# A change to a kernel

A Trainium2 kernel in raw Bass. Each change is traced through the code before it is run; then its result is given, and at the end why.

## The inputs

The reference program's inputs, by name, type and shape:

~~~text
x: float32 [8, 128, 512]
ctx_4096: float32 [8, 128, 512]
mask_Bx1x4096_ff1: float32 [8, 1, 512]
L0_xattn_Wq: float32 [64, 128]
L0_xattn_bq: float32 [64]
L0_xattn_Wk: float32 [64, 128]
L0_xattn_bk: float32 [64]
L0_xattn_Wv: float32 [64, 128]
L0_xattn_bv: float32 [64]
L0_xattn_Wo: float32 [128, 64]
L0_xattn_bo: float32 [128]
L0_ffn_gate_w: float32 [16, 512]
L0_ffn_bias: float32 [16]
L0_ffn_Wg: float32 [16, 256, 512]
L0_ffn_Wu: float32 [16, 256, 512]
L0_ffn_Wd: float32 [16, 512, 256]
L0_ffn_Sg: float32 [256, 512]
L0_ffn_Su: float32 [256, 512]
L0_ffn_Sd: float32 [512, 256]
L1_xattn_Wq: float32 [512, 512]
L1_xattn_bq: float32 [512]
L1_xattn_Wk: float32 [512, 512]
L1_xattn_bk: float32 [512]
L1_ffn_W: float32 [512, 512]
L1_ffn_bias: float32 [512]
L1_ffn_calib_min: float32 [512]
L1_ffn_calib_max: float32 [512]
L2_xattn_Wq: float32 [512, 512]
L2_xattn_Wk: float32 [512, 128]
L2_xattn_Wv: float32 [512, 128]
L2_xattn_Wo: float32 [512, 512]
L2_ffn_A: float32 [8, 16, 512]
L2_ffn_B: float32 [8, 512, 16]
L2_ffn_Wr: float32 [8, 512]
L2_ffn_br: float32 [8]
L3_ffn_gate_w: float32 [512, 8]
L3_ffn_up_w: float32 [512, 1024]
L3_ffn_down_w: float32 [1024, 512]
L3_ffn_fc1_w: float32 [512, 256]
L3_ffn_fc2_w: float32 [256, 512]
L3_ffn_expert_w: float32 [256, 256]
L3_ffn_ln_gamma: float32 [512]
L3_ffn_ln_beta: float32 [512]
~~~

## The kernel

This version passes the check below. Parts that the changes do not touch are left out, as marked.

~~~python
import concourse.bass as bass
from concourse import mybir
from contextlib import ExitStack
F32 = mybir.dt.float32
F32R = mybir.dt.float32r
BF16 = mybir.dt.bfloat16
ALU = mybir.AluOpType
ACT = mybir.ActivationFunctionType
AX = mybir.AxisListType
P = 128
B = 8
D = 512
NC = D // P
T = B * P
# ... lines 15 to 18 left out
RAW = 2048
LN_EPS = 1e-5
class Core:
    def __init__(self, nc, ctx, dram):
        self.nc, self.ctx, self.dram, self.sems = nc, ctx, dram, []
# ... lines 24 to 29 left out
        self.rs = [ctx.enter_context(nc.sbuf_tensor(f"rstd_{i}", [P, B], F32)) for i in range(2)]
        self.next = 0
        self.raw = ctx.enter_context(nc.sbuf_tensor("raw", [P, 2, RAW], F32))
        self.upcoming = []
        self.psum = ctx.enter_context(nc.psum_tensor("banks", [P, 8, BANK], F32))
    def sem(self, name):
        self.sems.append(self.nc.alloc_semaphore(name=name))
        return self.sems[-1]
    def prefetch(self, sp, name, sources=None):
# ... lines 39 to 51 left out
        self.next = 1 - self.next
# ... lines 53 to 55 left out
def sbuf(nc, scope, name, shape, dt=F32):
    return scope.enter_context(nc.sbuf_tensor(name, shape, dt))
class Norm:
    def __init__(self, core, scope, name, stat=None, mv=None, rs=None):
        self.core = core
# ... lines 61 to 72 left out
    def scale(self, pool, b):
# ... lines 74 to 86 left out
    def dve(self, dve, b):
        self.stats(dve, b, self.core.x[:, b, :])
# ... lines 89 to 95 left out
def load_inputs_in(core, lay):
    nc = core.nc
    ahead = Ahead(core, lay, "in")
# ... lines 99 to 129 left out
class NormTurned:
    def __init__(self, core, scope, name, hi, lo, bank=0, rows=2):
        self.core, self.hi, self.lo, self.first_bank, self.rows = core, hi, lo, bank, rows
        self.xn = sbuf(core.nc, scope, f"{name}_turn_xn", [P, rows, D])
        self.xn_ready = core.sem(f"{name}_xn_ready")
        self.turned = core.sem(f"{name}_turned")
# ... lines 136 to 141 left out
    def act(self, act, batches=range(B)):
        for b in batches:
            act.wait_ge(self.turned, b + 1)
            act.copy(self.tile(self.hi, b), self.bank(b)).then_inc(self.hi_ready, 1)
# ... lines 146 to 154 left out
    def dve(self, dve, batches=range(B)):
        for b in batches:
            if b >= self.rows:
                dve.wait_ge(self.turned, b - self.rows + 1)
            dve.tensor_scalar(self.xn[:, b % self.rows, :], self.core.x[:, b, :], self.core.mean(b),
                              self.core.rstd(b), ALU.subtract, ALU.mult)\
               .then_inc(self.xn_ready, 1)
            if b >= 1:
                self.rest(dve, b - 1)
            if b == B - 1:
                self.rest(dve, b)
    def rest(self, dve, b):
# ... lines 167 to 169 left out
class Weights:
    def __init__(self, core, name, pieces):
        self.core, self.name, self.pieces, self.raw = core, name, pieces, core.raw
# ... lines 173 to 175 left out
    def load(self, sp):
        for i, (src, _, _) in enumerate(self.pieces):
            if i >= 2:
                sp.wait_ge(self.lo_ready, i - 1)
                sp.dma_start(self.raw[:, i % 2, 0:src.shape[1]], src).then_inc(self.loaded[i % 2], 16)
    def prefetch(self, sp, sources=None):
# ... lines 182 to 220 left out
C_SELQ, C_SELK, C_MASKC, C_MASKA, C_BO = 0, 1, 2, 3, 4
# ... lines 222 to 225 left out
def l0_attention(core):
    nc, dram, ps = core.nc, core.dram, core.psum
    scale = float(A0_DH) ** -0.5
    with ExitStack() as lay:
# ... lines 230 to 239 left out
        with ExitStack() as part:
# ... lines 241 to 243 left out
            xn = sbuf(nc, part, "a0_xn", [P, 2, D])
# ... lines 245 to 254 left out
            ahead = Ahead(core, part, "a0")
# ... lines 256 to 283 left out
            Q_BANK, K_BANK, V_BANK, M_BANK, S_BANK = 0, 1, 2, 3, 4
# ... lines 285 to 304 left out
            with nc.Block() as block:
# ... lines 306 to 346 left out
                def _(act):
                    act.wait_ge(cols_ready, 1)
                    def split(u):
# ... lines 350 to 353 left out
                        act.activation(q_lo[:, :], ps[:, Q_BANK, :], ACT.Identity,
                                       bias=cols[:, C_SBQ + g:C_SBQ + g + 1],
                                       scale=cols[:, C_SELQ:C_SELQ + 1]).then_inc(q_sel_ready, 1)
# ... lines 357 to 359 left out
                        act.activation(k_hi[:, u % 2, :], kf[:, u % 2, :], ACT.Copy,
                                       scale=cols[:, C_SELK:C_SELK + 1]).then_inc(k_sel_ready, 1)
# ... lines 362 to 368 left out
                    for s in range(STEPS + 1):
                        u = s // 2
                        if s < STEPS:
# ... lines 372 to 374 left out
                            act.activation(e[:, u % 2, 2 * (s % 2):2 * (s % 2) + 2, :], ps[:, s_banks(s), :],
                                           ACT.Exp, scale=scale).then_inc(exp_ready, 1)
# ... lines 377 to 387 left out
                def _(dve):
                    def normalise(b):
                        if b >= 2:
                            dve.wait_ge(proj_done, A0_GROUPS * (b - 1))
                        dve.tensor_scalar(xn[:, b % 2, :], core.x[:, b, :], core.mean(b),
                                          core.rstd(b), ALU.subtract, ALU.mult).then_inc(xn_ready, 1)
                    def stack(u):
# ... lines 395 to 402 left out
                        dve.scalar_tensor_tensor(out=kf[:, u % 2, :], in0=ps[:, K_BANK, :],
                                                 scalar=cols[:, C_BK + g:C_BK + g + 1],
                                                 in1=mask_of(b), op0=ALU.add,
                                                 op1=ALU.mult).then_inc(kf_ready, 1)
# ... lines 407 to 409 left out
                        dve.scalar_tensor_tensor(out=q[:, u % 2, :], in0=ps[:, Q_BANK, :],
                                                 scalar=cols[:, C_BQ + g:C_BQ + g + 1],
                                                 in1=q_lo[:, :].bitcast(F32), op0=ALU.add,
                                                 op1=ALU.subtract).then_inc(q_ready, 1)
# ... lines 414 to 425 left out
                    def divide(u):
# ... lines 427 to 430 left out
                        dve.tensor_tensor(
# ... lines 432 to 435 left out
                            ALU.mult).then_inc(on_ready, 1)
# ... lines 437 to 473 left out
                    for b in range(B):
                        dve.wait_ge(out_done, b + 1)
                        dve.scalar_tensor_tensor(out=tmp[:, b % 2, :], in0=ps[:, OUT_BANK + b % 2, :],
                                                 scalar=cols[:, C_BO:C_BO + 1], in1=out_mask[:, b, :],
                                                 op0=ALU.add, op1=ALU.mult).then_inc(tmp_ready, 1)
# ... lines 479 to 598 left out
F0_E, F0_TOPK, F0_I = 16, 4, 256
F0_ALL = F0_E + 1
F0_IC = F0_I // P
F0_HALF = T // 2
F0_GU = NC * 2 * F0_I
F0_JOBS = 2 * F0_IC
FIRST = 0
# ... lines 606 to 612 stand in the diff
        hi = sbuf(nc, lay, "f0_xn_hi", [P, NC, T], F32R)
        lo = sbuf(nc, lay, "f0_xn_lo", [P, NC, T], F32R)
        turned = NormTurned(core, lay, "f0", hi, lo, bank=4, rows=B)
        ahead = Ahead(core, lay, "f0")
# ... lines 617 to 624 left out
        slot_no, tile_no, expert_no, tokens_no, lower, row_no = (const[:, i:j] for i, j in zip(at, at[1:]))
        before_f = sbuf(nc, lay, "f0_before_f", [P, 2 * P])
        before = sbuf(nc, lay, "f0_before", [P, 2 * P], BF16)
        score = sbuf(nc, lay, "f0_score", [P, B, F0_E])
        top = sbuf(nc, lay, "f0_top", [P, B, 8])
# ... lines 630 to 632 left out
        weight = sbuf(nc, lay, "f0_weight", [P, B, F0_TOPK])
# ... lines 634 to 640 left out
        picked = sbuf(nc, lay, "f0_picked", [P, B, F0_TOPK, F0_E])
        slot = sbuf(nc, lay, "f0_slot", [P, F0_PICKS])
        slot_u = sbuf(nc, lay, "f0_slot_u", [P, F0_PICKS], mybir.dt.uint32)
        slot_tile = sbuf(nc, lay, "f0_slot_tile", [P, F0_PICKS], mybir.dt.uint32)
        slot_row = sbuf(nc, lay, "f0_slot_row", [P, F0_PICKS], mybir.dt.uint32)
        past = sbuf(nc, lay, "f0_past", [P, F0_TILES, F0_E])
        owner_f = sbuf(nc, lay, "f0_owner_f", [P, F0_TILES])
        owner = sbuf(nc, lay, "f0_owner", [P, F0_TILES], mybir.dt.uint32)
# ... lines 649 to 656 stand in the diff
        dn_hi = sbuf(nc, lay, "f0_dn_hi", [P, F0_IC, D], F32R)
        dn_lo = sbuf(nc, lay, "f0_dn_lo", [P, F0_IC, D], F32R)
        sil = sbuf(nc, lay, "f0_sil", [P, 2, F0_HALF])
        z = sbuf(nc, lay, "f0_z", [P, 2, F0_HALF])
        z_hi = sbuf(nc, lay, "f0_z_hi", [P, F0_IC, T], F32R)
# ... lines 662 to 677 stand in the diff
        before_ready = core.sem("f0_before_ready")
        logits_done = core.sem("f0_logits_done")
        logit_ready, logits_turned = core.sem("f0_logit_ready"), core.sem("f0_logits_turned")
# ... lines 681 to 683 left out
        owner_ready, sent_ready = core.sem("f0_owner_ready"), core.sem("f0_sent_ready")
        tokens_done, token_ready = core.sem("f0_tokens_done"), core.sem("f0_token_ready")
        gu_hi_ready, gu_lo_ready = core.sem("f0_gu_hi_ready"), core.sem("f0_gu_lo_ready")
        dn_hi_ready, dn_lo_ready = core.sem("f0_dn_hi_ready"), core.sem("f0_dn_lo_ready")
        gu_done = core.sem("f0_gu_done")
# ... lines 689 to 707 stand in the diff
        def job_place(j):
            half, ic = divmod(j, F0_IC)
            return ic, slice(half * F0_HALF, (half + 1) * F0_HALF)
        with nc.Block() as block:
            @block.sync
            def _(sp):
# ... lines 714 to 716 left out
                sp.dma_start(before_f[:, :], dram["f0_before"]).then_inc(loaded, 16)
                for b in range(B):
# ... lines 719 to 750 stand in the diff
                    ic, cols = job_place(j)
                    act.wait_ge(gu_done, j + 1)
# ... lines 753 to 756 left out
                    if j == 0:
                        act.copy(flat_dn(dn_hi), dn).then_inc(dn_hi_ready, 1)
                    act.wait_ge(z_ready, j + 1)
                    act.copy(z_hi[:, ic, cols], z[:, j % 2, :]).then_inc(z_hi_ready, 1)
                def tile_x(t):
                    act.wait_ge(t_turned, t + 1)
                    if t >= 2:
                        act.wait_ge(t_gu_done, t - 1)
# ... lines 765 to 774 stand in the diff
                    if t >= 2:
# ... lines 776 to 781 stand in the diff
                act.copy(gate_hi[:, :, :], gate[:, :, :]).then_inc(gate_hi_ready, 1)
                turned.act(act, range(2, B))
                for h in range(HALVES):
                    act.wait_ge(logits_done, h + 1)
                    act.copy(logit[:, h * HT:(h + 1) * HT], ps[0:F0_E, LOGITS - h, :]).then_inc(logit_ready, 1)
                job(0)
                act.wait_ge(logits_turned, 1)
                act.activation(score[:, :, :], ps[:, LOGITS, 0:B * F0_E].rearrange(
                    "p (b e) -> p b e", b=B), ACT.Sigmoid).then_inc(sigmoid_ready, 1)
                for j in range(1, F0_JOBS):
                    job(j)
                act.wait_ge(gu_lo_ready, 1)
# ... lines 794 to 806 stand in the diff
                pool.tensor_copy(before[:, :], before_f[:, :]).then_inc(before_ready, 1)
                pool.wait_ge(gu_hi_ready, 1)
                pool.tensor_tensor(flat(gu_lo), gu, flat(gu_hi).bitcast(F32), ALU.subtract).then_inc(gu_lo_ready, 1)
                for j in range(F0_JOBS):
                    ic, cols = job_place(j)
                    pool.wait_ge(z_hi_ready, j + 1)
                    pool.tensor_tensor(z_lo[:, ic, cols], z[:, j % 2, :], z_hi[:, ic, cols].bitcast(F32),
                                       ALU.subtract).then_inc(z_lo_ready, 1)
                    if j == 0:
                        pool.wait_ge(dn_hi_ready, 1)
                        pool.tensor_tensor(flat_dn(dn_lo), dn, flat_dn(dn_hi).bitcast(F32),
# ... lines 818 to 837 stand in the diff
                def gated(j):
                    dve.wait_ge(sil_ready, j + 1)
                    if j >= 2:
                        dve.wait_ge(z_lo_ready, j - 1)
                    dve.tensor_tensor(z[:, j % 2, :], sil[:, j % 2, :], ps[:, 2 * (j % 2) + 1, :],
                                      ALU.mult).then_inc(z_ready, 1)
                def add(b):
                    dve.wait_ge(y_done, b + 1)
                    dve.tensor_tensor(core.x[:, b, :], ps[:, Y_BANK + b % Y_BANKS, :], core.x[:, b, :],
                                      ALU.add).then_inc(y_added, 1)
                steps = 0
                def after(instruction):
                    nonlocal steps
                    steps += 1
                    instruction.then_inc(step, 1)
                    dve.wait_ge(step, steps)
                def choose():
# ... lines 855 to 857 left out
                    for b in range(B):
                        ins = dve.max(top[:, b, :], score[:, b, :])
                    after(ins)
                    for b in range(B):
                        ins = dve.max_index(top_at[:, b, :], top[:, b, :], score[:, b, :])
# ... lines 863 to 867 left out
                    with nc.allow_low_precision("a sum of zeros and at most one 1"):
                        dve.tensor_reduce(chosen[:, 0:B, :], pick[:, :, :, :].rearrange("p b k e -> p b e k"),
                                          AX.X, ALU.add).then_inc(chosen_ready, 1)
                def weigh():
                    after(dve.tensor_reduce(total[:, :], top[:, :, 0:F0_TOPK], AX.X, ALU.add))
                    after(dve.tensor_scalar(total[:, :], total[:, :], 1e-20, None, ALU.add))
# ... lines 874 to 879 stand in the diff
                    after(dve.tensor_tensor(more[:, :, :], count.unsqueeze(2).broadcast_to([P, F0_E, B]),
                                            tokens_no.unsqueeze(1).broadcast_to([P, F0_E, B]), ALU.is_gt))
                    after(dve.tensor_reduce(tiles[:, :], more[:, :, :], AX.X, ALU.add))
                    after(dve.tensor_tensor(earlier[:, :, :], lower.rearrange("p (e f) -> p e f", e=F0_E),
                                            tiles[:, :].unsqueeze(1).broadcast_to([P, F0_E, F0_E]), ALU.mult))
# ... lines 885 to 890 left out
                    dve.tensor_tensor(past[:, :, :], tile_no.unsqueeze(2).broadcast_to([P, F0_TILES, F0_E]),
                                      ends[:, :].unsqueeze(1).broadcast_to([P, F0_TILES, F0_E]), ALU.is_ge)
                    after(dve.tensor_tensor(picked[:, :, :, :], pick[:, :, :, :],
                                            place[:, :, :].unsqueeze(2).broadcast_to([P, B, F0_TOPK, F0_E]),
                                            ALU.mult))
                    dve.tensor_reduce(owner_f[:, :], past[:, :, :], AX.X, ALU.add)
                    after(dve.tensor_reduce(slot[:, :], picked[:, :, :, :].rearrange("p b k e -> p (b k) e"),
# ... lines 898 to 903 stand in the diff
                def send(b):
                    n = slice(b * F0_TOPK, (b + 1) * F0_TOPK)
                    dve.tensor_tensor(at_row[:, n, :], slot_row[:, n].unsqueeze(2).broadcast_to([P, F0_TOPK, P]),
                                      slot_no.unsqueeze(1).broadcast_to([P, F0_TOPK, P]), ALU.is_equal)
                    after(dve.tensor_tensor(
# ... lines 909 to 925 stand in the diff
                    dve.tensor_tensor(t_x_lo[:, t % 2, :, :],
                                      ps[:, X_BANK + t % 2, :].rearrange("p (c s) -> p c s", c=NC),
                                      t_x_hi[:, t % 2, :, :].bitcast(F32), ALU.subtract).then_inc(t_x_lo_ready, 1)
                def tile_z(t):
# ... lines 930 to 932 left out
                    dve.tensor_tensor(t_z[:, t % 2, :], t_sil[:, t % 2, :], ps[:, GU_BANK + t % 2, F0_I:],
                                      ALU.mult).then_inc(t_z_ready, 1)
                def tile_zt(t):
                    dve.wait_ge(t_z_turned, t + 1)
                    if t >= 2:
                        dve.wait_ge(t_y_done, t - 1)
# ... lines 939 to 949 stand in the diff
                                  ALU.subtract).then_inc(gate_lo_ready, 1)
                turned.dve(dve, range(HB, B))
# ... lines 952 to 958 left out
                gated(3)
                for b in range(B):
# ... lines 961 to 992 stand in the diff
                    ic, cols = job_place(j)
                    if j >= 2:
                        pe.wait_ge(z_ready, j - 1)
                    for n in range(2):
                        out = ps[:, 2 * (j % 2) + n, :]
                        w = slice(ic * P, (ic + 1) * P)
# ... lines 999 to 1002 left out
                def down():
                    pe.wait_ge(dn_lo_ready, 1)
                    for b in range(B):
                        if b % HB == 0:
                            pe.wait_ge(z_lo_ready, F0_IC * (b // HB + 1))
                        if b >= Y_BANKS:
                            pe.wait_ge(y_added, b - Y_BANKS + 1)
# ... lines 1010 to 1039 left out
                def tokens():
                    for n in range(F0_PICKS):
                        if n % F0_TOPK == 0:
                            pe.wait_ge(sent_ready, n // F0_TOPK + 1)
                        mm = pe.matmul(ps[:, PLACE_BANK, 0:2 * F0_TILES], at_row[:, n, :],
# ... lines 1045 to 1050 stand in the diff
                        pe.wait_ge(t_x_lo_ready, t - 1)
                    for c in range(NC):
                        mm = pe.transpose(ps[:, X_BANK + t % 2, c * P:(c + 1) * P],
                                          t_rows[:, t % F0_BUFS, c * P:(c + 1) * P], core.ident[:, :])
                    mm.then_inc(t_turned, 1)
                def tile_gu(t):
                    pe.wait_ge(t_gu_lo_ready, t + 1)
# ... lines 1058 to 1065 left out
                    mm.then_inc(t_gu_done, 1)
                def tile_turn_z(t):
                    pe.wait_ge(t_z_ready, t + 1)
                    if t >= 2:
                        pe.wait_ge(t_zt_ready, t - 1)
                    for c in range(F0_IC):
                        mm = pe.transpose(ps[:, ZT_BANK + t % 2, c * P:(c + 1) * P],
# ... lines 1073 to 1084 stand in the diff
                logits()
                pe.wait_ge(gu_lo_ready, 1)
                job(0)
                turn_logits()
                job(1)
                job(2)
                places()
                job(3)
# ... lines 1093 to 1098 stand in the diff
                    if t + 1 < F0_TILES:
                        tile_turn(t + 1)
                    if t >= 1:
                        tile_down(t - 1)
                    tile_turn_z(t)
                tile_down(F0_TILES - 1)
def chunked(w):
    return w.rearrange("p c n -> p (c n)")
def l1_attention(core):
    nc, dram, ps = core.nc, core.dram, core.psum
    scale = float(D) ** -0.5
    with ExitStack() as lay:
        hi = sbuf(nc, lay, "a1_xn_hi", [P, NC, T], F32R)
        lo = sbuf(nc, lay, "a1_xn_lo", [P, NC, T], F32R)
        turned = NormTurned(core, lay, "a1", hi, lo)
# ... lines 1114 to 1137 left out
        ahead = Ahead(core, lay, "a1")
# ... lines 1139 to 1147 left out
        S_BANK, T_BANK = 4, 5
        PER_HALF = 2 * NC
        with nc.Block() as block:
# ... lines 1151 to 1160 left out
            def _(act):
                def proj_hi(n):
# ... lines 1163 to 1166 left out
                    act.activation(kq_hi[which][:, m, :], ps[:, 2 + n % 2, :], ACT.Identity,
                                   bias=bias[:, which, m:m + 1], scale=1.0).then_inc(hi_ready, 1)
# ... lines 1169 to 1177 left out
                def attn_hi(half):
# ... lines 1179 to 1181 left out
                    act.copy(at_hi[:, :], ps[:, T_BANK, :]).then_inc(at_hi_ready, 1)
# ... lines 1183 to 1272 left out
            def _(dve):
                def proj_lo(n):
                    which, m = n % PER_HALF // NC, n % NC
                    dve.wait_ge(hi_ready, n + 1)
                    dve.scalar_tensor_tensor(out=kq_lo[which][:, m, :], in0=ps[:, 2 + n % 2, :],
                                             scalar=bias[:, which, m:m + 1],
                                             in1=kq_hi[which][:, m, :].bitcast(F32),
                                             op0=ALU.add, op1=ALU.subtract).then_inc(lo_ready, 1)
# ... lines 1281 to 1288 left out
                def attn_lo(half):
# ... lines 1290 to 1293 left out
                    dve.tensor_tensor(at_lo[:, :], ps[:, T_BANK, :], at_hi[:, :].bitcast(F32),
                                      ALU.subtract).then_inc(at_lo_ready, 1)
                def add(half):
                    dve.wait_ge(inv_ready, half + 1)
                    for i in range(HB):
                        b = half * HB + i
                        dve.wait_ge(y_done, b + 1)
                        dve.scalar_tensor_tensor(out=core.x[:, b, :], in0=ps[:, 6 + b % 2, :],
                                                 scalar=inv[:, b:b + 1], in1=core.x[:, b, :],
                                                 op0=ALU.mult, op1=ALU.add).then_inc(x_ready, 1)
# ... lines 1304 to 1324 left out
ROUND = 1.5 * 2.0 ** 23
def l1_ffn(core):
    nc, dram, ps = core.nc, core.dram, core.psum
    with ExitStack() as lay:
# ... lines 1329 to 1338 left out
        xn = sbuf(nc, lay, "f1_xn", [P, B, D])
# ... lines 1340 to 1351 left out
        ahead = Ahead(core, lay, "f1")
# ... lines 1353 to 1364 left out
        with nc.Block() as block:
# ... lines 1366 to 1425 left out
            def _(act):
                act.wait_ge(negmean_ready, 1)
                for b in range(B):
                    act.activation(xn[:, b, :], core.x[:, b, :], ACT.Identity, bias=negmean[:, b:b + 1],
                                   scale=1.0).then_inc(centred, 1)
# ... lines 1431 to 1448 left out
            def _(dve):
                steps = 0
                def after(instruction):
                    nonlocal steps
                    steps += 1
                    instruction.then_inc(step, 1)
                    dve.wait_ge(step, steps)
                dve.tensor_scalar(negmean[:, :], core.means(), -1.0, None, ALU.mult).then_inc(negmean_ready, 1)
                def weights():
# ... lines 1458 to 1460 left out
                    for m in range(NC):
                        ins = dve.tensor_scalar(wide[:, m, :], wide[:, m, :], rs[:, m:m + 1], None, ALU.mult)
                    ins.then_inc(wide_ready, 1)
                    after(dve.reciprocal(rs_inv[:, :], rs[:, :]))
                    for m in range(NC):
                        ins = dve.tensor_scalar(wr[:, m, :], w[:, m, :], rs_inv[:, m:m + 1], ROUND,
# ... lines 1467 to 1470 left out
                def clip(half):
                    for b in range(half * HB, (half + 1) * HB):
# ... lines 1473 to 1477 left out
                        ins = dve.tensor_reduce(mxm[:, b:b + 1], xn[:, b, :], AX.X, ALU.max)
# ... lines 1479 to 1548 left out
def l2_project(core, q_st, k_st, v):
    nc, dram, ps = core.nc, core.dram, core.psum
    with ExitStack() as part:
        hi = sbuf(nc, part, "a2_xn_hi", [P, NC, T], F32R)
        lo = sbuf(nc, part, "a2_xn_lo", [P, NC, T], F32R)
        turned = NormTurned(core, part, "a2", hi, lo)
# ... lines 1555 to 1586 left out
        def stack_tile(n, i):
            kind, half, m = jobs[n]
            rows = slice(half * HT, (half + 1) * HT)
            return k_st[:, i, rows] if kind == "k" else q_st[:, m * A2_REP + i, rows]
        with nc.Block() as block:
# ... lines 1592 to 1606 left out
            def _(act):
# ... lines 1608 to 1612 left out
                def stacks(n):
                    for i in (0, 2):
                        act.wait_ge(stack_done, 4 * n + i + 1)
                        if jobs[n][0] == "k":
                            ins = act.activation(stack_tile(n, i), ps[:, 4 + i, :], ACT.Identity,
                                                 bias=ones_row[:, 0:1], scale=1.0)
                        else:
                            ins = act.copy(stack_tile(n, i), ps[:, 4 + i, :])
# ... lines 1621 to 1640 left out
            def _(dve):
# ... lines 1642 to 1646 left out
                def stacks(n):
                    for i in (1, 3):
                        dve.wait_ge(stack_done, 4 * n + i + 1)
                        if jobs[n][0] == "k":
                            ins = dve.tensor_scalar(stack_tile(n, i), ps[:, 4 + i, :], ones_row[:, 0:1],
                                                    None, ALU.add)
                        else:
                            ins = dve.tensor_copy(stack_tile(n, i), ps[:, 4 + i, :])
# ... lines 1655 to 1722 left out
def l2_attend(core, q_st, k_st, v):
    nc, dram, ps = core.nc, core.dram, core.psum
    scale = float(A2_DH) ** -0.5
    with ExitStack() as part:
# ... lines 1727 to 1739 left out
        ahead = Ahead(core, part, "a2")
# ... lines 1741 to 1749 left out
        M_BANK, O_BANK, S_BANK, ON_BANK = 0, 2, 4, 3
# ... lines 1751 to 1935 left out
def l2_ffn(core):
    nc, dram, ps = core.nc, core.dram, core.psum
    with ExitStack() as lay:
        hi = sbuf(nc, lay, "f2_xn_hi", [P, NC, T], F32R)
        lo = sbuf(nc, lay, "f2_xn_lo", [P, NC, T], F32R)
        turned = NormTurned(core, lay, "f2", hi, lo)
# ... lines 1942 to 1948 left out
        weight = sbuf(nc, lay, "f2_weight", [P, B, F2_H])
# ... lines 1950 to 1957 left out
        ahead = Ahead(core, lay, "f2")
# ... lines 1959 to 1967 left out
        LOW_BANK, G_BANK, T_BANK, Y_BANK = 2, 4, 6, 0
# ... lines 1969 to 2047 left out
                def after(instruction):
                    nonlocal steps
                    steps += 1
                    instruction.then_inc(step, 1)
                    dve.wait_ge(step, steps)
# ... lines 2053 to 2087 left out
def l3_attention(core):
    nc, dram, ps = core.nc, core.dram, core.psum
    scale = float(P) ** -0.5
    with ExitStack() as lay:
# ... lines 2092 to 2101 left out
        xn = sbuf(nc, lay, "a3_xn", [P, 2, D])
# ... lines 2103 to 2111 left out
        ahead = Ahead(core, lay, "a3")
# ... lines 2113 to 2119 left out
        S_BANK, T_BANK, Y_BANK = 0, 2, 4
# ... lines 2121 to 2273 left out
def l3_ffn(core):
    nc, dram, ps = core.nc, core.dram, core.psum
    with ExitStack() as lay:
        hi = sbuf(nc, lay, "f3_xn_hi", [P, NC, T], F32R)
        lo = sbuf(nc, lay, "f3_xn_lo", [P, NC, T], F32R)
        turned = NormTurned(core, lay, "f3", hi, lo)
# ... lines 2280 to 2291 left out
        top = sbuf(nc, lay, "f3_top", [P, B, F3_E])
# ... lines 2293 to 2295 left out
        def piece(name, parts, a, b):
# ... lines 2297 to 2324 left out
        JOB_BANK, G_BANK, SIDE_BANK, MAIN_BANK = 2, 4, 5, 6
# ... lines 2326 to 2328 left out
        with nc.Block() as block:
# ... lines 2330 to 2360 left out
            def _(act):
                def evacuate(n):
                    half, kind, m = jobs[n]
# ... lines 2364 to 2407 left out
            def _(dve):
                def evacuate(n):
                    half, kind, m = jobs[n]
# ... lines 2411 to 2420 left out
                def add_side(b):
# ... lines 2422 to 2430 left out
                    dve.tensor_scalar(both[:, b % 2, :], both[:, b % 2, :], norm.mean(b), norm.rstd(b),
                                      ALU.subtract, ALU.mult).then_inc(unit_ready, 1)
# ... lines 2433 to 2436 left out
                def routing():
                    dve.wait_ge(logits_turned, 1)
                    for b in range(B):
                        ins = dve.max(top[:, b, :], ps[:, G_BANK, b * F3_E:(b + 1) * F3_E])
                    ins.then_inc(top_ready, 1)
# ... lines 2442 to 2459 left out
            def _(pe):
                def product(n):
                    half, kind, m = jobs[n]
# ... lines 2463 to 2550 left out
        np.arange(P, dtype=f32), np.arange(F0_TILES, dtype=f32), np.arange(F0_E, dtype=f32),
# ... lines 2552 to 2598 left out
        core = Core(nc, ctx, dram)
        loads = first_loads(dram)
        core.upcoming = loads[LAYERS[0]]
# ... lines 2602 to 2641 left out
def kernel(**inputs):
    import concourse.bacc as bacc
    from concourse.bass_utils import run_bass_kernel_spmd
    nc = bacc.Bacc("TRN2", target_bir_lowering=False, num_devices=1)
    arrays = {f"in_{k}": v for k, v in laid_out(inputs).items()}
    dram = {k[3:]: nc.dram_tensor(k, v.shape, mybir.dt.from_np(v.dtype), kind="ExternalInput").ap()
# ... lines 2648 to 2653 stand in the diff
~~~

## The check

Each version is built for the chip and then run in the instruction-level simulator with its race detector on. The run must end, and the outputs must be finite and agree with the reference within bounds. A version can fail by a data race, a semaphore race, a deadlock, NaN or inf, wrong values, a read of memory that it has not written, or a refusal by the build. The simulator fills memory that was never written with NaN and refuses most reads of bytes that still belong to an earlier tile.

## Change 1, to the kernel above

~~~diff
--- before.py
+++ after.py
@@ -606,7 +606,8 @@
 F0_PICKS = B * F0_TOPK
 F0_TILES = (T * F0_TOPK + F0_E * (P - 1)) // P
 F0_BUFS = 3
-F0_GATHERS = 8
+F0_W_BUFS = 2
+F0_PIECES = 3
 def l0_ffn(core):
     nc, dram, ps = core.nc, core.dram, core.psum
     with ExitStack() as lay:
@@ -649,8 +650,17 @@
         at_row = sbuf(nc, lay, "f0_at_row", [P, F0_PICKS, P], BF16)
         at_tile = sbuf(nc, lay, "f0_at_tile", [P, F0_PICKS, F0_TILES], BF16)
         sent = sbuf(nc, lay, "f0_sent", [P, F0_PICKS, 2, F0_TILES], BF16)
+        sent_weight = sbuf(nc, lay, "f0_sent_weight", [P, F0_PICKS, F0_PIECES, F0_TILES], BF16)
+        fresh = sbuf(nc, lay, "f0_fresh", [P, F0_TILES], mybir.dt.uint32)
+        piece = sbuf(nc, lay, "f0_weight_piece", [P, F0_PIECES, F0_PICKS], BF16)
+        rest = sbuf(nc, lay, "f0_weight_rest", [P, F0_PIECES, F0_PICKS])
+        below = sbuf(nc, lay, "f0_below", [P, F0_TILES])
+        empty = sbuf(nc, lay, "f0_empty", [P, F0_TILES])
         token_row = sbuf(nc, lay, "f0_token_row", [P, F0_TILES])
+        token_f = sbuf(nc, lay, "f0_token_f", [P, F0_TILES])
         token = sbuf(nc, lay, "f0_token", [P, F0_TILES], mybir.dt.uint32)
+        target = sbuf(nc, lay, "f0_target", [P, F0_TILES], mybir.dt.uint32)
+        slot_weight = sbuf(nc, lay, "f0_slot_weight", [P, F0_TILES])
         gu, dn = core.raw[:, 0, :], core.raw[:, 1, 0:F0_IC * D]
         gu_hi = sbuf(nc, lay, "f0_gu_hi", [P, NC, 2, F0_I], F32R)
         gu_lo = sbuf(nc, lay, "f0_gu_lo", [P, NC, 2, F0_I], F32R)
@@ -662,16 +672,15 @@
         z_lo = sbuf(nc, lay, "f0_z_lo", [P, F0_IC, T], F32R)
         def flat(w):
             return w[:, :, :, :].rearrange("p c g i -> p (c g i)")
-        t_gu = sbuf(nc, lay, "f0_t_gu", [P, F0_BUFS, NC, 2 * F0_I])
-        t_dn = sbuf(nc, lay, "f0_t_dn", [P, F0_BUFS, F0_IC, D])
+        t_gu = sbuf(nc, lay, "f0_t_gu", [P, F0_W_BUFS, NC, 2 * F0_I])
+        t_dn = sbuf(nc, lay, "f0_t_dn", [P, F0_W_BUFS, F0_IC, D])
         t_rows = sbuf(nc, lay, "f0_t_rows", [P, F0_BUFS, D])
+        t_y = turned.xn[:, 0:F0_BUFS, :]
         t_gu_hi = [flat(gu_hi), hi[:, 0:2, :].rearrange("p c t -> p (c t)")]
         t_gu_lo = [flat(gu_lo), lo[:, 0:2, :].rearrange("p c t -> p (c t)")]
         t_x_hi, t_x_lo = (part[:, 2, :].rearrange("p (i c s) -> p i c s", i=2, c=NC) for part in (hi, lo))
-        t_y = core.raw[:, 1, 0:F0_BUFS * D].rearrange("p (i n) -> p i n", i=F0_BUFS)
         t_sil, t_z = sil[:, :, 0:F0_I], z[:, :, 0:F0_I]
         t_zt = z[:, :, F0_I:].rearrange("p i (c s) -> p i c s", c=F0_IC)
-        gathered = turned.xn
         loaded = core.sem("f0_gate_loaded")
         rows_stored = core.sem("f0_rows_stored")
         gate_hi_ready, gate_lo_ready = core.sem("f0_gate_hi_ready"), core.sem("f0_gate_lo_ready")
@@ -689,19 +698,20 @@
         sil_ready, z_ready = core.sem("f0_sil_ready"), core.sem("f0_z_ready")
         z_hi_ready, z_lo_ready = core.sem("f0_z_hi_ready"), core.sem("f0_z_lo_ready")
         y_done, y_added = core.sem("f0_y_done"), core.sem("f0_y_added")
-        t_gu_loaded = [core.sem(f"f0_t_gu_loaded_{i}") for i in range(F0_BUFS)]
-        t_dn_loaded = [core.sem(f"f0_t_dn_loaded_{i}") for i in range(F0_BUFS)]
+        target_ready, weights_sent = core.sem("f0_target_ready"), core.sem("f0_weights_sent")
+        slot_weights_done, slot_weight_ready = core.sem("f0_slot_weights_done"), core.sem("f0_slot_weight_ready")
+        sum_stored, sum_loaded = core.sem("f0_sum_stored"), [core.sem(f"f0_sum_loaded_{b}") for b in range(B)]
+        t_added = core.sem("f0_t_added")
+        t_gu_loaded = [core.sem(f"f0_t_gu_loaded_{i}") for i in range(F0_W_BUFS)]
+        t_dn_loaded = [core.sem(f"f0_t_dn_loaded_{i}") for i in range(F0_W_BUFS)]
         t_rows_loaded = [core.sem(f"f0_t_rows_loaded_{i}") for i in range(F0_BUFS)]
-        t_stored = [core.sem(f"f0_t_stored_{i}") for i in range(F0_BUFS)]
         t_turned = core.sem("f0_t_turned")
         t_x_hi_ready, t_x_lo_ready = core.sem("f0_t_x_hi_ready"), core.sem("f0_t_x_lo_ready")
         t_gu_hi_ready, t_gu_lo_ready = core.sem("f0_t_gu_hi_ready"), core.sem("f0_t_gu_lo_ready")
         t_gu_done, t_sil_ready, t_z_ready = (core.sem(f"f0_t_{n}") for n in ("gu_done", "sil_ready", "z_ready"))
         t_z_turned, t_zt_ready = core.sem("f0_t_z_turned"), core.sem("f0_t_zt_ready")
         t_y_done, t_y_ready = core.sem("f0_t_y_done"), core.sem("f0_t_y_ready")
-        g_loaded = [core.sem(f"f0_g_loaded_{i}") for i in range(F0_GATHERS)]
-        g_added = core.sem("f0_g_added")
-        Y_BANK, Y_BANKS, PLACE_BANK, LOGITS = 4, 2, 6, 7
+        Y_BANK, Y_BANKS, PLACE_BANK, LOGITS, WEIGHT_BANK = 4, 2, 6, 7, 7
         X_BANK, GU_BANK, ZT_BANK, TY_BANK = 0, 2, 4, 6
         def flat_dn(w):
             return w[:, :, :].rearrange("p c n -> p (c n)")
@@ -719,32 +729,42 @@
                     sp.wait_ge(turned.xn_ready, b + 1)
                     sp.dma_start(dram["f0_xn_rows"][b * P:(b + 1) * P, :], turned.xn[:, b, :])\
                       .then_inc(rows_stored, 16)
-                def load(t):
-                    i = t % F0_BUFS
+                def load_gu(t):
+                    i = t % F0_W_BUFS
                     e = sp.value_load(owner[0:1, t:t + 1], min_val=1, max_val=F0_E)
-                    if t >= F0_BUFS:
-                        sp.wait_ge(t_gu_lo_ready, t - F0_BUFS + 1)
+                    new = sp.value_load(fresh[0:1, t:t + 1], min_val=0, max_val=1)
+                    if t >= F0_W_BUFS:
+                        sp.wait_ge(t_gu_lo_ready, t - F0_W_BUFS + 1)
                     sp.dma_start(t_gu[:, i, :, :].rearrange("p c n -> p (c n)"),
-                                 dram["f0_gu"][bass.ds(e, 1)].rearrange("e p n -> p (e n)"))\
+                                 dram["f0_gu"][bass.ds(e, 1)].rearrange("e p n -> p (e n)"), cond=new)\
                       .then_inc(t_gu_loaded[i], 16)
-                    if t >= F0_BUFS:
-                        sp.wait_ge(t_y_done, t - F0_BUFS + 1)
+                def load_dn(t):
+                    i = t % F0_W_BUFS
+                    e = sp.value_load(owner[0:1, t:t + 1], min_val=1, max_val=F0_E)
+                    new = sp.value_load(fresh[0:1, t:t + 1], min_val=0, max_val=1)
+                    if t >= F0_W_BUFS:
+                        sp.wait_ge(t_y_done, t - F0_W_BUFS + 1)
                     sp.dma_start(t_dn[:, i, :, :].rearrange("p c n -> p (c n)"),
-                                 dram["f0_dn"][bass.ds(e, 1)].rearrange("e p n -> p (e n)"))\
+                                 dram["f0_dn"][bass.ds(e, 1)].rearrange("e p n -> p (e n)"), cond=new)\
                       .then_inc(t_dn_loaded[i], 16)
-                sp.wait_ge(owner_ready, 1)
-                for t in range(F0_BUFS):
-                    load(t)
+                sp.wait_ge(owner_ready, 3)
+                load_gu(0)
+                load_gu(1)
+                load_dn(0)
+                load_dn(1)
+                for b in range(B):
+                    sp.wait_ge(y_added, b + 1)
+                    sp.dma_start(dram["f0_sum"][b * P:(b + 1) * P, :], core.x[:, b, :]).then_inc(sum_stored, 16)
+                sp.dma_start(dram["f0_sum"][T:T + P, :], core.x[:, 0, :]).then_inc(sum_stored, 16)
                 for t in range(F0_TILES):
-                    if t + F0_BUFS < F0_TILES:
-                        load(t + F0_BUFS)
-                    sp.wait_ge(t_y_ready, t + 1)
-                    sp.dma_start(dram["f0_y_rows"][t * P:(t + 1) * P, :], t_y[:, t % F0_BUFS, :])\
-                      .then_inc(t_stored[t % F0_BUFS], 16)
-                sp.wait_ge(t_gu_done, F0_TILES)
-                for i in range(F0_BUFS):
-                    sp.wait_ge(t_stored[i], 16 * len(range(i, F0_TILES, F0_BUFS)))
+                    if t + 2 < F0_TILES:
+                        load_gu(t + 2)
+                    if t >= 1 and t + 1 < F0_TILES:
+                        load_dn(t + 1)
                 core.prefetch(sp, "f0")
+                sp.wait_ge(t_added, 16 * F0_TILES)
+                for b in range(B):
+                    sp.dma_start(core.x[:, b, :], dram["f0_sum"][b * P:(b + 1) * P, :]).then_inc(sum_loaded[b], 16)
             @block.scalar
             def _(act):
                 def job(j):
@@ -765,10 +785,10 @@
                     act.copy(t_x_hi[:, t % 2, :, :], ps[:, X_BANK + t % 2, :].rearrange("p (c s) -> p c s", c=NC))\
                        .then_inc(t_x_hi_ready, 1)
                 def tile_gu_hi(t):
-                    act.wait_ge(t_gu_loaded[t % F0_BUFS], 16 * (t // F0_BUFS + 1))
+                    act.wait_ge(t_gu_loaded[t % F0_W_BUFS], 16 * (t // F0_W_BUFS + 1))
                     if t >= 2:
                         act.wait_ge(t_gu_done, t - 1)
-                    act.copy(t_gu_hi[t % 2], t_gu[:, t % F0_BUFS, :, :].rearrange("p c n -> p (c n)"))\
+                    act.copy(t_gu_hi[t % 2], t_gu[:, t % F0_W_BUFS, :, :].rearrange("p c n -> p (c n)"))\
                        .then_inc(t_gu_hi_ready, 1)
                 def tile_silu(t):
                     act.wait_ge(t_gu_done, t + 1)
@@ -776,6 +796,12 @@
                         act.wait_ge(t_z_ready, t - 1)
                     act.activation(t_sil[:, t % 2, :], ps[:, GU_BANK + t % 2, 0:F0_I], ACT.Silu)\
                        .then_inc(t_sil_ready, 1)
+                def tile_y(t):
+                    act.wait_ge(t_y_done, t + 1)
+                    if t >= F0_BUFS:
+                        act.wait_ge(t_added, 16 * (t - F0_BUFS + 1))
+                    act.activation(t_y[:, t % F0_BUFS, :], ps[:, TY_BANK + t % 2, :], ACT.Copy,
+                                   scale=slot_weight[:, t:t + 1]).then_inc(t_y_ready, 1)
                 turned.act(act, range(0, 2))
                 act.copy(flat(gu_hi), gu).then_inc(gu_hi_ready, 1)
                 act.wait_ge(loaded, 64)
@@ -794,13 +820,18 @@
                 act.wait_ge(z_lo_ready, F0_JOBS)
                 act.wait_ge(gu_done, F0_JOBS)
                 tile_gu_hi(0)
+                tile_gu_hi(1)
                 tile_x(0)
+                act.wait_ge(slot_weight_ready, 1)
                 for t in range(F0_TILES):
-                    if t + 1 < F0_TILES:
-                        tile_gu_hi(t + 1)
                     tile_silu(t)
                     if t + 1 < F0_TILES:
                         tile_x(t + 1)
+                    if t + 2 < F0_TILES:
+                        tile_gu_hi(t + 2)
+                    if t >= 1:
+                        tile_y(t - 1)
+                tile_y(F0_TILES - 1)
             @block.gpsimd
             def _(pool):
                 pool.wait_ge(loaded, 64)
@@ -818,20 +849,31 @@
                                            ALU.subtract).then_inc(dn_lo_ready, 1)
                 pool.wait_ge(rows_stored, 16 * B)
                 pool.wait_ge(token_ready, 1)
-                for t in range(F0_TILES):
+                def gather(t):
                     if t >= F0_BUFS:
                         pool.wait_ge(t_turned, t - F0_BUFS + 1)
                     pool.indirect_dma_start(t_rows[:, t % F0_BUFS, :], None, dram["f0_xn_rows"],
                                             bass.IndirectOffsetOnAxis(ap=token[:, t:t + 1], axis=0))\
                         .then_inc(t_rows_loaded[t % F0_BUFS], 16)
-                for i in range(F0_BUFS):
-                    pool.wait_ge(t_stored[i], 16 * len(range(i, F0_TILES, F0_BUFS)))
-                for n in range(F0_PICKS):
-                    if n >= F0_GATHERS:
-                        pool.wait_ge(g_added, n - F0_GATHERS + 1)
-                    pool.indirect_dma_start(gathered[:, n % F0_GATHERS, :], None, dram["f0_y_rows"],
-                                            bass.IndirectOffsetOnAxis(ap=slot_u[:, n:n + 1], axis=0))\
-                        .then_inc(g_loaded[n % F0_GATHERS], 16)
+                def scatter(t):
+                    pool.wait_ge(t_y_ready, t + 1)
+                    if t:
+                        pool.wait_ge(t_added, 16 * t)
+                    pool.indirect_dma_start(dram["f0_sum"],
+                                            bass.IndirectOffsetOnAxis(ap=target[:, t:t + 1], axis=0),
+                                            t_y[:, t % F0_BUFS, :], None, compute_op=ALU.add)\
+                        .then_inc(t_added, 16)
+                for t in range(F0_BUFS):
+                    gather(t)
+                pool.wait_ge(sum_stored, 16 * (B + 1))
+                pool.wait_ge(target_ready, 1)
+                for t in range(F0_TILES):
+                    if t + F0_BUFS < F0_TILES:
+                        gather(t + F0_BUFS)
+                    if t >= 2:
+                        scatter(t - 2)
+                scatter(F0_TILES - 2)
+                scatter(F0_TILES - 1)
                 ahead.pool(pool)
             @block.vector
             def _(dve):
@@ -874,6 +916,13 @@
                     after(dve.reciprocal(total[:, :], total[:, :]))
                     after(dve.tensor_tensor(weight[:, :, :], top[:, :, 0:F0_TOPK],
                                             total[:, :].unsqueeze(2).broadcast_to([P, B, F0_TOPK]), ALU.mult))
+                    left = weight[:, :, :].rearrange("p b k -> p (b k)")
+                    for i in range(F0_PIECES):
+                        with nc.allow_low_precision("the rest goes to the next piece"):
+                            after(dve.tensor_copy(piece[:, i, :], left))
+                        if i + 1 < F0_PIECES:
+                            after(dve.tensor_tensor(rest[:, i, :], left, piece[:, i, :], ALU.subtract))
+                            left = rest[:, i, :]
                 def put():
                     dve.wait_ge(placed, 1)
                     count = ps[:, PLACE_BANK, B * F0_E:(B + 1) * F0_E]
@@ -898,6 +947,10 @@
                                             AX.X, ALU.add))
                     dve.tensor_scalar(owner[:, :], owner_f[:, :], 1.0, float(F0_E), ALU.add, ALU.min)\
                        .then_inc(owner_ready, 1)
+                    dve.memset(fresh[:, 0:F0_W_BUFS], 1).then_inc(owner_ready, 1)
+                    dve.wait_ge(owner_ready, 2)
+                    dve.tensor_tensor(fresh[:, F0_W_BUFS:], owner[:, F0_W_BUFS:],
+                                      owner[:, 0:F0_TILES - F0_W_BUFS], ALU.not_equal).then_inc(owner_ready, 1)
                     after(dve.tensor_copy(slot_u[:, :], slot[:, :]))
                     dve.tensor_scalar(slot_tile[:, :], slot_u[:, :], 7, None, ALU.logical_shift_right)
                     after(dve.tensor_scalar(slot_row[:, :], slot_u[:, :], P - 1, None, ALU.bitwise_and))
@@ -909,17 +962,35 @@
                         at_tile[:, n, :], slot_tile[:, n].unsqueeze(2).broadcast_to([P, F0_TOPK, F0_TILES]),
                         tile_no.unsqueeze(1).broadcast_to([P, F0_TOPK, F0_TILES]), ALU.is_equal))
                     dve.tensor_scalar(sent[:, n, 0, :], at_tile[:, n, :], row_no, None, ALU.mult)
-                    dve.tensor_scalar(sent[:, n, 1, :], at_tile[:, n, :], float(b), None, ALU.mult)\
+                    dve.tensor_scalar(sent[:, n, 1, :], at_tile[:, n, :], float(b - B), None, ALU.mult)\
                        .then_inc(sent_ready, 1)
+                def send_weights(b):
+                    n = slice(b * F0_TOPK, (b + 1) * F0_TOPK)
+                    for i in range(F0_PIECES):
+                        ins = dve.tensor_tensor(sent_weight[:, n, i, :], at_tile[:, n, :],
+                                                piece[:, i, n].unsqueeze(2).broadcast_to([P, F0_TOPK, F0_TILES]),
+                                                ALU.mult)
+                    ins.then_inc(weights_sent, 1)
                 def tokens():
                     dve.wait_ge(tokens_done, 1)
                     after(dve.tensor_copy(token_row[:, :], ps[:, PLACE_BANK, 0:F0_TILES]))
-                    dve.scalar_tensor_tensor(out=token[:, :], in0=ps[:, PLACE_BANK, F0_TILES:2 * F0_TILES],
-                                             scalar=float(P), in1=token_row[:, :], op0=ALU.mult, op1=ALU.add)\
-                       .then_inc(token_ready, 1)
+                    after(dve.scalar_tensor_tensor(out=token_f[:, :], in0=ps[:, PLACE_BANK, F0_TILES:2 * F0_TILES],
+                                                   scalar=float(P), in1=token_row[:, :], op0=ALU.mult, op1=ALU.add))
+                    after(dve.tensor_scalar(below[:, :], token_f[:, :], 0.0, float(T), ALU.is_lt, ALU.mult))
+                    dve.tensor_tensor(token[:, :], token_f[:, :], below[:, :], ALU.add).then_inc(token_ready, 1)
+                    after(dve.tensor_scalar(empty[:, :], token_f[:, :], 0.0, row_no, ALU.is_ge, ALU.mult))
+                    dve.scalar_tensor_tensor(out=target[:, :], in0=token_f[:, :], scalar=float(T), in1=empty[:, :],
+                                             op0=ALU.add, op1=ALU.add).then_inc(target_ready, 1)
+                def slot_weights():
+                    dve.wait_ge(slot_weights_done, 1)
+                    w = [ps[:, WEIGHT_BANK, i * F0_TILES:(i + 1) * F0_TILES] for i in range(F0_PIECES)]
+                    after(dve.tensor_copy(slot_weight[:, :], w[2]))
+                    after(dve.tensor_tensor(slot_weight[:, :], w[1], slot_weight[:, :], ALU.add))
+                    dve.tensor_tensor(slot_weight[:, :], w[0], slot_weight[:, :], ALU.add)\
+                       .then_inc(slot_weight_ready, 1)
                 def tile_gu_lo(t):
                     dve.wait_ge(t_gu_hi_ready, t + 1)
-                    dve.tensor_tensor(t_gu_lo[t % 2], t_gu[:, t % F0_BUFS, :, :].rearrange("p c n -> p (c n)"),
+                    dve.tensor_tensor(t_gu_lo[t % 2], t_gu[:, t % F0_W_BUFS, :, :].rearrange("p c n -> p (c n)"),
                                       t_gu_hi[t % 2].bitcast(F32), ALU.subtract).then_inc(t_gu_lo_ready, 1)
                 def tile_x_lo(t):
                     dve.wait_ge(t_x_hi_ready, t + 1)
@@ -939,11 +1010,6 @@
                     dve.tensor_copy(t_zt[:, t % 2, :, :],
                                     ps[:, ZT_BANK + t % 2, 0:F0_I].rearrange("p (c s) -> p c s", c=F0_IC))\
                        .then_inc(t_zt_ready, 1)
-                def tile_y(t):
-                    dve.wait_ge(t_y_done, t + 1)
-                    if t >= F0_BUFS:
-                        dve.wait_ge(t_stored[t % F0_BUFS], 16 * (t // F0_BUFS))
-                    dve.tensor_copy(t_y[:, t % F0_BUFS, :], ps[:, TY_BANK + t % 2, :]).then_inc(t_y_ready, 1)
                 turned.dve(dve, range(0, HB))
                 dve.wait_ge(gate_hi_ready, 1)
                 dve.tensor_tensor(gate_lo[:, :, :], gate[:, :, :], gate_hi[:, :, :].bitcast(F32),
@@ -961,32 +1027,24 @@
                     send(b)
                     add(b)
                 tokens()
+                for b in range(B):
+                    send_weights(b)
                 dve.wait_ge(z_lo_ready, F0_JOBS)
                 dve.wait_ge(dn_lo_ready, 1)
                 tile_gu_lo(0)
+                tile_gu_lo(1)
+                slot_weights()
                 tile_x_lo(0)
                 for t in range(F0_TILES):
-                    if t + 1 < F0_TILES:
-                        tile_gu_lo(t + 1)
                     tile_z(t)
                     if t + 1 < F0_TILES:
                         tile_x_lo(t + 1)
-                    if t >= 1:
-                        tile_y(t - 1)
                     tile_zt(t)
-                tile_y(F0_TILES - 1)
-                dve.wait_ge(y_added, B)
-                for n in range(F0_PICKS):
-                    b, k = divmod(n, F0_TOPK)
-                    dve.wait_ge(g_loaded[n % F0_GATHERS], 16 * (n // F0_GATHERS + 1))
-                    if k:
-                        dve.wait_ge(g_added, n)
-                    dve.scalar_tensor_tensor(out=core.x[:, b, :], in0=gathered[:, n % F0_GATHERS, :],
-                                             scalar=weight[:, b, k:k + 1], in1=core.x[:, b, :],
-                                             op0=ALU.mult, op1=ALU.add).then_inc(g_added, 1)
-                    if k == F0_TOPK - 1:
-                        dve.wait_ge(g_added, n + 1)
-                        ahead.dve(dve, b)
+                    if t + 2 < F0_TILES:
+                        tile_gu_lo(t + 2)
+                for b in range(B):
+                    dve.wait_ge(sum_loaded[b], 16)
+                    ahead.dve(dve, b)
             @block.tensor
             def _(pe):
                 def job(j):
@@ -1045,6 +1103,14 @@
                                        sent[:, n, :, :].rearrange("p i t -> p (i t)"),
                                        start=n == 0, stop=n == F0_PICKS - 1)
                     mm.then_inc(tokens_done, 1)
+                def slot_weights():
+                    for n in range(F0_PICKS):
+                        if n % F0_TOPK == 0:
+                            pe.wait_ge(weights_sent, n // F0_TOPK + 1)
+                        mm = pe.matmul(ps[:, WEIGHT_BANK, 0:F0_PIECES * F0_TILES], at_row[:, n, :],
+                                       sent_weight[:, n, :, :].rearrange("p i t -> p (i t)"),
+                                       start=n == 0, stop=n == F0_PICKS - 1)
+                    mm.then_inc(slot_weights_done, 1)
                 def tile_turn(t):
                     pe.wait_ge(t_rows_loaded[t % F0_BUFS], 16 * (t // F0_BUFS + 1))
                     if t >= 2:
@@ -1073,12 +1139,12 @@
                                           t_z[:, t % 2, c * P:(c + 1) * P], core.ident[:, :])
                     mm.then_inc(t_z_turned, 1)
                 def tile_down(t):
-                    pe.wait_ge(t_dn_loaded[t % F0_BUFS], 16 * (t // F0_BUFS + 1))
+                    pe.wait_ge(t_dn_loaded[t % F0_W_BUFS], 16 * (t // F0_W_BUFS + 1))
                     pe.wait_ge(t_zt_ready, t + 1)
                     if t >= 2:
                         pe.wait_ge(t_y_ready, t - 1)
                     for c in range(F0_IC):
-                        mm = pe.matmul(ps[:, TY_BANK + t % 2, :], t_zt[:, t % 2, c, :], t_dn[:, t % F0_BUFS, c, :],
+                        mm = pe.matmul(ps[:, TY_BANK + t % 2, :], t_zt[:, t % 2, c, :], t_dn[:, t % F0_W_BUFS, c, :],
                                        start=c == 0, stop=c == F0_IC - 1)
                     mm.then_inc(t_y_done, 1)
                 turned.pe(pe)
@@ -1093,6 +1159,7 @@
                 down()
                 tokens()
                 pe.wait_ge(y_added, B)
+                slot_weights()
                 tile_turn(0)
                 for t in range(F0_TILES):
                     tile_gu(t)
@@ -2648,6 +2715,6 @@
             for k, v in arrays.items()}
     dram["out"] = nc.dram_tensor("out", (B, P, D), F32, kind="ExternalOutput").ap()
     dram["f0_xn_rows"] = nc.dram_tensor("f0_xn_rows", (T, D), F32, kind="Internal").ap()
-    dram["f0_y_rows"] = nc.dram_tensor("f0_y_rows", (F0_TILES * P, D), F32, kind="Internal").ap()
+    dram["f0_sum"] = nc.dram_tensor("f0_sum", (T + P, D), F32, kind="Internal").ap()
     build(nc, dram)
     return run_bass_kernel_spmd(nc, [arrays], core_ids=[0]).results[0]["out"]
~~~

### Trace

1. The diff in order.
 - Constants: `F0_GATHERS` goes; `F0_W_BUFS = 2` and `F0_PIECES = 3` come.
 - Buffers: adds `sent_weight`, `fresh`, `piece`, `rest`, `below`, `empty`, `token_f`, `target`, `slot_weight`. `t_gu` and `t_dn` go from 3 to 2 slots. `t_y` moves from `core.raw` to `turned.xn[:, 0:3, :]`.
 - Semaphores: the `t_stored`, `g_*` sets go; weight, sum and `t_added` ones come. `WEIGHT_BANK = 7`.
 - SP: conditional weight loads, stores of x to `f0_sum`, final loads back into x.
 - ACT: takes `tile_y` with scaling; `tile_gu_hi` runs two ahead.
 - Pool: accumulating scatter replaces the second gather.
 - DVE: bf16 pieces of the weights, `fresh`, token offset by `-B`, `target`, `slot_weights`.
 - PE: `slot_weights` into bank 7; two-slot `t_dn`.
 - DRAM: `f0_sum` of (T + P, D).

2. Space and semaphores. `F0_TILES` = (4096 + 16·127)//128 = 47 and `F0_PICKS` = 32. Added bytes per partition: `sent_weight` 32·3·47·2 = 9024, `piece` 192, `rest` 384, six [P, 47] tensors of 188 bytes = 1128; total 10,728. Freed: 8192 from `t_gu`, 4096 from `t_dn`. The space falls. Semaphores: 5 + 8 + 1 = 14 added; 2 + 3 + 8 + 1 = 14 removed.

3. Token arithmetic. `float(b - B)` runs from -8 to -1, exact in BF16. An occupied slot gets 128·(b-8)+row, between -1024 and -1; an empty slot gets 0. `below` is 1024 when negative, so `token` is the true row, or 0 for an empty slot. `empty` is `row_no` when the value is ≥ 0, so `target` is the token, or 1024 + partition. The largest is 1151, and `f0_sum` has 1152 rows. Every dependent pair has an `after` between; `token` and `target` have their own increments.

4. Can one scatter repeat an index? The Trainium skill's DMA page states that duplicate indices in one scatter lose additions. A tile belongs to one expert and the four picks of a token are distinct experts, so its tokens are distinct; the empty slots go to distinct rows 1024 + p. Between scatters, `pool.wait_ge(t_added, 16 * t)` waits for all earlier ones in full. The accumulate is on the Pool queue, where that page requires it.

5. Who writes `f0_sum` first? SP stores eight blocks after `y_added` b+1, then `dram["f0_sum"][T:T + P, :]` from x[:, 0]. Nine stores give 144, and Pool waits `16 * (B + 1)` = 144 before any scatter. The padding rows are therefore written. The loads back wait `t_added` 16·47 = 752, which also follows every store's read of x. DVE waits `sum_loaded[b]`, one semaphore each, before `ahead.dve`.

6. `fresh`. The owner write brings `owner_ready` to 1, the memset to 2, DVE waits 2, the comparison brings 3; SP waits 3. Only DVE increments on the printed lines. `fresh[t]` compares owner[t] with owner[t-2], the previous tenant of slot t % 2. A skipped load therefore leaves the same expert's weights, also through a chain of skips; tiles 0 and 1 always load. Does a skipped DMA still increment by 16? `t_gu_loaded` is awaited at 16·(t//2 + 1), so the code needs it. The Trainium skill does not say; no printed line shows otherwise. This remains an uncertainty.

7. Slot reuse for weights. `load_gu(2)` waits `t_gu_lo_ready` 1, so slot 0 was read by DVE, and by ACT before it. `load_dn(2)` waits `t_y_done` 1, after `tile_down(0)`. In the SP loop, t=0 gives gu(2); t=1 gives gu(3), dn(2); t=44 gives gu(46), dn(45); t=45 gives dn(46); t=46 gives none. All 47 are loaded once.

8. Deadlock at the start. ACT does gu_hi(0), gu_hi(1), x(0), then waits `slot_weight_ready`. DVE needs only gu_hi(0) and gu_hi(1) before `slot_weights`. PE `slot_weights` needs `weights_sent` 1 to 8, sent before DVE's tile code. Pool waits `sum_stored` only after gathers 0 to 2; SP stores depend only on `y_added`. No cycle here.

9. Middle trip, t=10. PE: gu(10), turn(11), down(9), turn_z(10). down(9) needs `t_y_ready` 8, thus y(7), done in ACT trip 8 after gu_hi(10). gu_hi(10) needs load_gu(10), issued after load_dn(8), which waits `t_y_done` 7: down(6), PE trip 7. y(7) waits `t_added` 16·5, scatter(4), Pool trip 6, after gather(9), which waits `t_turned` 7: turn(6). Each edge points to an earlier trip. At the end, scatter(44) is trip 46 and the last two follow; y(46) needs scatter(43). It drains.

10. Bank 7. Earlier users are logits and the sigmoid read; `choose` consumes the scores, and PE waits `y_added` 8 before `slot_weights`. Later, `tile_down(1)` writes bank 7. Could DVE still be reading weights? ACT waits `slot_weight_ready`, then `tile_silu(0)`; `tile_z`, `tile_zt` and `t_zt_ready` 2 follow. The bank is free by semaphores. Bank 6: DVE `tokens` reads it before `tile_zt(0)`, which gates `tile_down(0)`.

11. `t_y` in `turned.xn`. The row stores read xn; `tile_y(0)` writes it. Chain: Pool waits `rows_stored` 128, gather(0), `t_rows_loaded`, turn(0), on to `t_y_done` 1. The PE transposes of xn come earlier in PE order. Slot reuse waits `t_added` 16·(t-2), covering scatter(t-3).

12. Removed SP waits before `core.prefetch`. Taking `core.raw` as its target, `gu` and `dn` must have been read. `load_gu(46)` waits `t_gu_lo_ready` 45; DVE had waited `dn_lo_ready`, and ACT `gu_lo_ready`, before their tile code. `t_y` no longer lies in raw, so the `t_stored` waits are not needed. The prefetch body is left out.

13. Earlier gu_hi(1) and gu_lo(1) overwrite `hi[:, 0:2]` and `lo[:, 0:2]`. ACT waits `gu_done` 4; PE logits come before that. DVE's `add` waited `y_done`, after all jobs. These are closed.

14. Operands. `tile_y` is `ACT.Copy` from PSUM to SBUF with a [P, 1] scale, the form used for `k_hi`. `slot_weights` gives each DVE op one PSUM tensor. The weights split into three BF16 pieces hold 24 bits, and each PSUM element sums one nonzero term, so precision is kept. 3·47 = 141 columns fit a bank. `weights_sent` sits on the last of three in-order DVE writes, and `rest` steps are each waited. The call of `weigh` is in left-out lines; it must precede `send_weights`.

15. Weighing. No printed line gives a race, a cycle, an unwritten read or a wrong index. The riskiest new access is the accumulating scatter into `f0_sum`, closed by `pool.wait_ge(t_added, 16 * t)` and `sum_stored` 144. Left open is the increment of a skipped conditional load, which would show as a deadlock. The forecast is a pass.

Verdict before the run: it passes the check (chance of passing: 80 in 100).

### Result

The version passed the check. It also gave the right result on a Trainium2 chip.

## Why change 1 passed

A near version was refused by the build:

~~~text
AssertionError: ran out of SBUF while allocating tensor f0_t_y (dt.float32[128, 3, 512]); need 6144B, have 1696B (base=227648, top=229344)
  line 2719, in kernel: build(nc, dram)
  line 2672, in build: layer(core)
  line 678, in l0_ffn: t_y = sbuf(nc, lay, "f0_t_y", [P, F0_BUFS, D])
  line 57, in sbuf: return scope.enter_context(nc.sbuf_tensor(name, shape, dt))
~~~

From that version to this one:

~~~diff
--- before.py
+++ after.py
@@ -676,5 +676,5 @@
         t_dn = sbuf(nc, lay, "f0_t_dn", [P, F0_W_BUFS, F0_IC, D])
         t_rows = sbuf(nc, lay, "f0_t_rows", [P, F0_BUFS, D])
-        t_y = sbuf(nc, lay, "f0_t_y", [P, F0_BUFS, D])
+        t_y = turned.xn[:, 0:F0_BUFS, :]
         t_gu_hi = [flat(gu_hi), hi[:, 0:2, :].rearrange("p c t -> p (c t)")]
         t_gu_lo = [flat(gu_lo), lo[:, 0:2, :].rearrange("p c t -> p (c t)")]
~~~

The near version gave `t_y` a buffer of its own, `sbuf(nc, lay, "f0_t_y", [P, F0_BUFS, D])`. That is 3·512·4 = 6144 bytes per partition, and the message says 1696 were left (229344 − 227648), so the build stopped 4448 bytes short. The line `t_y = turned.xn[:, 0:F0_BUFS, :]` allocates nothing: it reuses three rows of the eight-row `f0_turn_xn`. The rule that decides it, that the layer's live tensors must fit below the allocator's top, comes from the message.

The alias is then the place that could most easily have broken, because `turned.xn` has earlier readers: SP's stores to `f0_xn_rows` and PE's transposes. Pool's `pool.wait_ge(rows_stored, 16 * B)` waits for all eight stores, 128, before the first gather. `tile_y(0)` comes after that gather through `t_rows_loaded`, the turn, the gate/up product and `t_y_done`. PE runs `turned.pe(pe)` before any tile work. A row is rewritten only after `act.wait_ge(t_added, 16 * (t - F0_BUFS + 1))`, when the scatter that read it has landed in full.

The scatter itself is kept sound by distinct targets within each tile and by `pool.wait_ge(t_added, 16 * t)` between scatters, as the Trainium skill's DMA page requires for accumulates.

The trace in hindsight. The forecast was right. Step 11 decided the line that differs, giving `rows_stored` 128 and the chain to `tile_y(0)`.

Step 2's "The space falls" is true: 10,728 bytes are added against 12,288 freed, and `t_y` takes none, being an alias both before and after the change. The near version shows how little was left; the step did not credit the alias.

Step 9's "Each edge points to an earlier trip" is false: down(9) is in PE trip 10, y(7) in ACT trip 8, but gu_hi(10) is also in ACT trip 8, issued before y(7); there program order carries the edge.

The pass settles step 6's doubt: skipped loads did not hang the run. Step 12 rested on the unprinted prefetch body, step 14 on the unprinted call of `weigh`. Step 14's "the form used for `k_hi`" is false as to the source: that copy reads `kf`, not `ps`; the printed activation with a [P, 1] scale that reads `ps` is the one for `q_lo`, with `ACT.Identity`.

To carry over. When a change adds buffers to a nearly full layer, check whether each new name allocates or aliases; for an alias, list the old tenant's readers, the stores included, and find the wait that puts each before the first new write.
